# Gated cross-attention, squared-ReLU feed-forward, distance alignment and quantised last layer

A Trainium2 kernel in raw Bass, and a series of changes to it. Each change is traced through the code, then its result is given.

The attention phase handles 32 batches in a software pipeline: each trip of `iteration` works on several batches at once, named by offsets such as `z = i.off(-1)` and `y = i.off(-2)`. Each engine runs its own stream of instructions, and semaphores that are mostly raised once per batch order the streams. The eight PSUM banks are divided into two for `s1`, two for `s2`, one for `oacc` and three for `wb`, and the three `wb` banks serve 18 uses in rotation. The feed-forward part splits its low-rank term in two steps: `low_copy` writes `lowt` from `B_NORMS`, and `low_rank_half` then subtracts on two 32-partition groups before `fc` multiplies by `low2`. The alignment phase and the last layer run after the attention phase.

## The inputs

The reference program's inputs, by name, type and shape:

~~~text
x: float32 [32, 256, 256]
ctx_1024: float32 [32, 256, 256]
g_xattn: float32 [2]
g_ffn: float32 [2]
L0_xattn_wq: float32 [256, 256]
L0_xattn_wk: float32 [256, 256]
L0_xattn_wv: float32 [256, 256]
L0_xattn_wo: float32 [256, 256]
L0_ffn_fast_b: float32 [16, 16]
L0_ffn_w_fc: float32 [1024, 256]
L0_ffn_w_proj: float32 [256, 1024]
L0_ffn_u: float32 [1024, 16]
L0_ffn_v: float32 [16, 256]
L0_ffn_gate: float32 []
L1_ffn_w1: float32 [1024, 256]
L1_ffn_b1: float32 [1024]
L1_ffn_w2: float32 [256, 1024]
L1_ffn_b2: float32 [256]
~~~

## The kernel

This version passes the check below. Parts that the changes do not touch are left out, as marked.

~~~python
from contextlib import ExitStack
import numpy as np
import concourse.bass as bass
from concourse import mybir
F32 = mybir.dt.float32
BF16 = mybir.dt.bfloat16
F16 = mybir.dt.float16
F32R = mybir.dt.float32r
I32 = mybir.dt.int32
ALU = mybir.AluOpType
ACT = mybir.ActivationFunctionType
AX = mybir.AxisListType
P = 128
NB, S, D = 32, 256, 256
NH, DH = 16, 16
F = 1024
RANK = 16
T = S // P
C = D // P
FT = F // P
EPS = 1e-5
BIG = 3.0e38
MAGIC = 12582912.0
RSQRT_SEED = float(0x5F3759DF)
HPG = 4
NG = NH // HPG
HW = P // HPG
NPAIR = 8
Q_PARTS = [0, 1, 0, 1, 2, 0]
K_PARTS = [0, 0, 1, 1, 0, 2]
MAXROW = DH * len(Q_PARTS)
ROWS = 8
NCH = S // ROWS
NBLK = 4
BW = S // NBLK
NSTEP = NCH + NBLK - 1
ND = 4
LEFT = 1024.0
class Batch:
    def __init__(self, half, p):
        self.half, self.p = half, p
        self.n = 2 * half + p
    def off(self, k):
        k += self.p
        return Batch(self.half + k // 2, k % 2)
# ... lines 46 to 56 left out
    def __init__(self, eng, sem):
        self.eng, self.sem, self.base, self.n = eng, sem, 0, 0
    def tick(self, ins):
        self.n += 1
        ins.then_inc(self.sem, 1)
    def link(self, ins):
        self.tick(ins)
        self.hold()
    def hold(self):
        self.eng.wait_ge(self.sem, self.base + self.n)
    def tick_event(self):
        self.n += 1
        self.eng.sem_inc(self.sem, 1)
# ... lines 70 to 75 left out
def attention_phase(nc, io, scr):
    with ExitStack() as ctx:
        def sb(name, shape, dt=F32):
            return ctx.enter_context(nc.sbuf_tensor(name, shape, dt))
        def sem(name):
            return ctx.enter_context(nc.semaphore(name))
# ... lines 82 to 121 left out
        s1 = [ctx.enter_context(nc.psum_tensor(f"s1_{r}", [P, T, S], F32)) for r in range(2)]
        s2 = [ctx.enter_context(nc.psum_tensor(f"s2_{r}", [P, T, S], F32)) for r in range(2)]
        oacc = ctx.enter_context(nc.psum_tensor("oacc", [P, 2, S], F32))
        wb = [ctx.enter_context(nc.psum_tensor(f"wb{r}", [P, 2, S], F32)) for r in range(3)]
        (B_TURN_X, B_KEYS, B_TURN_ON, B_PROJ, B_OUT, B_QUERIES, B_VALUES, B_TURN_Y, B_XH2, B_PRODUCTS, B_NORMS,
         B_TURN_O0, B_FC0, B_FC1, B_FC2, B_MAX, B_FC3, B_TURN_O1) = (wb[u % 3] for u in range(18))
        B_FC, B_TURN_O = (B_FC0, B_FC1, B_FC2, B_FC3), (B_TURN_O0, B_TURN_O1)
        names = ["xhat_t", "q_mm", "k_mm", "v_mm", "max_t", "o_t", "on_t", "wo_mm", "xh2_t",
                 "fc_mm", "pr_mm", "y_t", "bb_mm", "ab_mm", "s1_mm", "s2_mm", "av_mm",
                 "xT_cp", "qh_cp", "kh_cp", "vw_cp", "onT_cp", "x2T_cp", "x2_low", "low_mm", "low_cp", "low_low", "relu", "expd", "o_cp", "yT_cp", "bb_cp",
                 "dist", "aa_sum",
                 "ln1", "q_rem", "k_rem", "maxed", "max_split", "normed", "x1_res", "ln2", "x2_res", "ln3",
                 "d_part",
                 "q_parts_mid", "k_parts_mid", "q_parts", "k_parts", "squared", "sq_high", "sq_low", "y_sq",
                 "q_out", "k_out", "max_in", "x2_out", "d_out", "stats_chain", "norm_chain", "sp_tick", "pool_tick"]
        e = {n: sem(n) for n in names}
        x_in, c_in, xr_in, cT_in, cD_in = (
            [sem(f"{n}{p}") for p in range(2)] for n in ("x_in", "c_in", "xr_in", "cT_in", "cD_in"))
        kq_in = [[sem(f"kq_in{p}_{half}") for half in range(2)] for p in range(2)]
        NQ = len(K_PARTS) + len(Q_PARTS)
        tok = "(t p) d -> p t d"
        feat = "(c p) s -> p c s"
        x_d, c_d, ct_d = io["x"], io["ctx_1024"], io["ctx_T"]
        block = ctx.enter_context(nc.Block())
        def run(iteration, eng, chains=()):
            for n in range(-4, 3):
                iteration(Batch(n // 2, n % 2))
            before = [ch.n for ch in chains]
            iteration(Batch(1, 1))
            start = [ch.n for ch in chains]
            step = [2 * (b - a) for a, b in zip(before, start)]
            with eng.Fori(2, NB // 2 - 2) as h:
                for ch, st in zip(chains, step):
                    ch.base = (h - 2) * st
                iteration(Batch(h, 0))
                iteration(Batch(h, 1))
            for ch, st, a in zip(chains, step, start):
                assert ch.n - a == st
                ch.base = (NB // 2 - 5) * st
            for n in range(NB - 4, NB + 2):
                iteration(Batch(n // 2, n % 2))
        def there(b):
            return not isinstance(b.n, int) or 0 <= b.n < NB
        @block.sync
        def _(sp):
            def w(s, count, most=NB):
                done(sp, e[s] if isinstance(s, str) else s, count, most, e["sp_tick"])
            def load_x(b):
                w("ln1", b.n - 1)
                sp.dma_start(xin[b.p][:], x_d[b.n].rearrange(tok, p=P)).then_inc(x_in[b.p], 16)
            def load_res(b):
                w("x1_res", b.n - 1)
                sp.dma_start(xres[b.p][:], x_d[b.n].rearrange(tok, p=P)).then_inc(xr_in[b.p], 16)
            def load_ctx(b):
                w("aa_sum", T * (b.n - 1), T * NB)
                sp.dma_start(cin[b.p][:], c_d[b.n].rearrange(tok, p=P)).then_inc(c_in[b.p], 16)
            def load_ctx_turned(b):
                w("v_mm", b.n - 1)
                sp.dma_start(cT[b.p][:], ct_d[b.n].rearrange(feat, p=P)).then_inc(cT_in[b.p], 16)
            def load_ctx_products(b):
                w("ab_mm", b.n - 1)
                sp.dma_start(cD[b.p][:], ct_d[b.n].rearrange(feat, p=P)).then_inc(cD_in[b.p], 16)
            def parts_out(b, parts, made, out, dram):
                w(made, b.n + 1)
                for half in range(2):
                    w(kq_in[1 - b.p][half], 16 * NQ * (b.off(-1).half + 1), 16 * NQ * NB)
                sp.dma_start(dram.rearrange("a (m p) t -> p (a m) t", p=P),
                             parts[:].rearrange("p a m t -> p (a m) t")).then_inc(e[out], 16)
            def stack_in(b, half, out, dram, st, order):
                w("s2_mm", NH * (b.n - 2) + NH // 2 * (half + 1), NH * NB)
                w(out, 16 * (b.n + 1), 16 * NB)
                heads = slice(NH // 2 * half, NH // 2 * (half + 1))
                for blk, part in enumerate(order):
                    sp.dma_start(st[b.p][DH * blk:DH * blk + DH, heads, :],
                                 dram[part].rearrange("(h r) t -> r h t", r=DH)[:, heads, :])\
                        .then_inc(kq_in[b.p][half], 16)
            def max_rows(b):
                w("max_split", b.n + 1)
                w("s2_mm", NH * (b.n - 1), NH * NB)
                for part in range(2):
                    sp.dma_start(qst[b.p][MAXROW + part:MAXROW + part + 1, :, :].rearrange("o h (a t) -> o (h a) t", t=P),
                                 nsp[:, part:part + 1, :].rearrange("m o t -> m o t")).then_inc(e["max_in"], 16)
            def store_x2(b):
                w("x2_res", b.n + 1)
                sp.dma_start(scr["x2"][b.n].rearrange(tok, p=P), x2[:]).then_inc(e["x2_out"], 16)
            def store_d(b):
                w("dist", b.n + 1)
                for t in range(T):
                    sp.dma_start(scr["d"].rearrange("k b (t p) c -> p t b k c", p=P)[:, t, b.n, :, :],
                                 dd[:, t, :].rearrange("p (k c) -> p k c", c=BW)).then_inc(e["d_out"], 16)
            def iteration(i):
                s, a, ct, x, z, y = i.off(1), i.off(2), i.off(3), i.off(4), i.off(-1), i.off(-2)
                if there(s):
                    stack_in(s, 1, "k_out", scr["k"], kst, K_PARTS)
                    stack_in(s, 1, "q_out", scr["q"], qst, Q_PARTS)
                if there(x):
                    load_x(x)
                if there(i):
                    load_res(i)
                    load_ctx(i)
                if there(z):
                    load_ctx_products(z)
                if there(a):
                    parts_out(a, kp, "k_parts", "k_out", scr["k"])
                if there(y):
                    store_x2(y)
                if there(ct):
                    load_ctx_turned(ct)
                if there(a):
                    parts_out(a, qp, "q_parts", "q_out", scr["q"])
                    stack_in(a, 0, "k_out", scr["k"], kst, K_PARTS)
                if there(y):
                    store_d(y)
                if there(a):
                    stack_in(a, 0, "q_out", scr["q"], qst, Q_PARTS)
                if there(s):
                    max_rows(s)
# ... lines 239 to 242 left out
        def _(pe):
            def w(s, count, most=NB):
                done(pe, e[s] if isinstance(s, str) else s, count, most)
            def transposes(dst, src):
                for c in range(C):
                    for t in range(T):
                        last = pe.transpose(dst[:, c, t * P:t * P + P], src[:, t, c * P:c * P + P], ident[:])
                return last
# ... lines 251 to 256 left out
            def turn_x(b):
                w("ln1", b.n + 1)
                w("max_split", b.n - 1), w("xT_cp", b.n)
                transposes(B_TURN_X, xhat).then_inc(e["xhat_t"], 1)
            def keys(b):
                w(cT_in[b.p], 16 * (b.half + 1), 16 * NB)
                w("relu", 4 * (b.n - 3), 4 * NB), w("kh_cp", b.n), w("k_rem", b.n)
                project(B_KEYS, wkT, cT[b.p], "k_mm")
            def turn_on(b):
                w("normed", 2 * (b.n + 1), 2 * NB)
                transposes(B_TURN_ON, on).then_inc(e["on_t"], 1)
# ... lines 268 to 285 left out
            def queries(b):
                w("xT_cp", b.n + 1)
                w("onT_cp", b.n - 2), w("qh_cp", b.n), w("q_rem", b.n)
                project(B_QUERIES, wqT, xT, "q_mm")
# ... lines 290 to 307 left out
            def max_transpose(b):
                w("maxed", NH * (b.n + 1), NH * NB)
                w("relu", 4 * (b.n - 2) + 1, 4 * NB), w("vw_cp", b.n + 1)
                pe.transpose(B_MAX[0:2 * NH, 0, 0:P], nmax[:], ident[:]).then_inc(e["max_t"], 1)
# ... lines 312 to 321 left out
                w("expd", NH * b.n + HPG * (g + 1), NH * NB)
                if g == 0:
                    w("vw_cp", b.n + 1)
                w("o_cp", NG * b.n + g, NG * NB)
                for t in range(T):
                    for j in range(HPG):
                        last = pe.matmul(oacc[HW * j:HW * j + HW, g % 2, :], vw[b.p][:, t, HPG * g + j, :],
                                         pt[(HPG * g + j) % (2 * HPG)][:, t, :],
                                         start=(t == 0), stop=(t == T - 1))
                last.then_inc(e["av_mm"], 1)
            def turn_o(b, half):
                w("o_cp", NG * b.n + 2 * half + 2, NG * NB)
                if half == 0:
                    w("x2T_cp", b.n), w("x2_low", b.n), w("qh_cp", b.n + 3), w("q_rem", b.n + 3)
                else:
                    w("relu", 4 * (b.n - 1) + 3, 4 * NB), w("normed", 2 * b.n + 1, 2 * NB)
                for g in range(2):
                    for t in range(T):
                        last = pe.transpose(B_TURN_O[half][:, t, g * P:g * P + P],
                                            osb[:, 2 * half + g, t * P:t * P + P], ident[:])
                last.then_inc(e["o_t"], 1)
            def turn_y(b):
                w("ln3", b.n + 1)
                w("x1_res", b.n + 2)
                transposes(B_TURN_Y, yn).then_inc(e["y_t"], 1)
            def turn_xh2(b):
                w("ln2", b.n + 1)
                w("qh_cp", b.n + 4), w("q_rem", b.n + 4)
                transposes(B_XH2, xh2).then_inc(e["xh2_t"], 1)
            def products(b):
                w("yT_cp", b.n + 1), w(cD_in[b.p], 16 * (b.half + 1), 16 * NB)
                w("vw_cp", b.n + 4)
                for t in range(T):
                    for c in range(C):
                        last = pe.matmul(B_PRODUCTS[:, t, :], cD[b.p][:, c, t * P:t * P + P], yT[:, c, :],
                                         start=(c == 0), stop=(c == C - 1))
                last.then_inc(e["ab_mm"], 1)
            def row_norms(b):
                w("y_sq", b.n + 1)
                for c in range(C):
                    last = pe.matmul(B_NORMS[:, 0, :], ones[:], ysq[:, c, :], start=(c == 0), stop=(c == C - 1))
                last.then_inc(e["bb_mm"], 1)
            def low_rank(b):
                w("x2T_cp", b.n + 1), w("x2_low", b.n + 1)
                w("x1_res", b.n + 1), w("low_low", b.n)
                for c in range(C):
                    pe.matmul(B_NORMS[:, 1, :], low1[:, c, :], x2h[:, c, :], start=(c == 0), stop=False)
                    last = pe.matmul(B_NORMS[:, 1, :], low1[:, c, :], x2l[:, c, :], start=False, stop=(c == C - 1))
                last.then_inc(e["low_mm"], 1)
            def fc(b, k):
                if k == 0:
                    w("x2T_cp", b.n + 1), w("x2_low", b.n + 1), w("low_low", b.n + 1), w("low_cp", b.n + 1)
                    w("d_part", b.n), w("vw_cp", b.n + 3)
                elif k == 1:
                    w("bb_cp", b.n)
                elif k == 2:
                    w("normed", 2 * (b.n + 1) + 1, 2 * NB)
                else:
                    w("relu", 4 * b.n + 2, 4 * NB)
                for j in range(2):
                    f = 2 * k + j
                    for c in range(C):
                        pe.matmul(B_FC[k][:, j, :], wfcT[:, c, f * P:f * P + P], x2l[:, c, :], start=(c == 0), stop=False)
                        pe.matmul(B_FC[k][:, j, :], wfcT[:, c, f * P:f * P + P], x2h[:, c, :], start=False, stop=False)
                    last = pe.matmul(B_FC[k][:, j, :], low2[:, f * P:f * P + P], lowt[:], start=False, stop=True)
                last.then_inc(e["fc_mm"], 1)
            def iteration(i):
                s, a, z, y = i.off(1), i.off(2), i.off(-1), i.off(-2)
                if there(a):
                    turn_x(a)
                    keys(a)
                if there(z):
                    turn_on(z)
                if there(s):
                    scores1(s, 0, 2)
                if there(y):
                    proj(y, 0)
                if there(s):
                    scores1(s, 2, 4)
                if there(i):
                    scores2(i, 0, 2)
                if there(y):
                    proj(y, 1)
                if there(s):
                    scores1(s, 4, 6)
                if there(i):
                    scores2(i, 2, 4)
                if there(z):
                    out_proj(z)
                if there(a):
                    queries(a)
                if there(i):
                    values(i, 0)
                    scores2(i, 4, 6)
                if there(s):
                    values_proj(s)
                    scores1(s, 6, 8)
                if there(i):
                    scores2(i, 6, 8)
                    values(i, 1)
                if there(y):
                    turn_y(y)
                if there(z):
                    turn_xh2(z)
                if there(y):
                    products(y)
                    row_norms(y)
                if there(z):
                    low_rank(z)
                if there(i):
                    scores2(i, 8, 10)
                if there(s):
                    scores1(s, 8, 10)
                if there(i):
                    turn_o(i, 0)
                if there(z):
# ... lines 438 to 457 left out
                if there(s):
                    max_transpose(s)
                if there(z):
                    fc(z, 3)
                if there(i):
                    turn_o(i, 1)
            run(iteration, pe)
        @block.scalar
        def _(act):
            def w(s, count, most=NB):
                done(act, e[s] if isinstance(s, str) else s, count, most)
            def xT_copy(b):
                w("xhat_t", b.n + 1), w("q_mm", b.n)
                act.activation(xT[:], B_TURN_X[:], ACT.Copy).then_inc(e["xT_cp"], 1)
            def kh_copy(b):
                w("k_mm", b.n + 1), w("k_out", 16 * b.n, 16 * NB)
                act.activation(kp[:, 0, :, :], B_KEYS[:], ACT.Copy).then_inc(e["kh_cp"], 1)
            def qh_copy(b):
                w("q_mm", b.n + 1), w("q_out", 16 * b.n, 16 * NB)
                act.activation(qp[:, 0, :, :], B_QUERIES[:], ACT.Copy, scale=1.0 / 16).then_inc(e["qh_cp"], 1)
            def middle_part(b, rem, r, parts, s):
                w(rem, b.n + 1)
                act.activation(parts[:, 1, :, :], r[:], ACT.Copy).then_inc(e[s], 1)
            def onT_copy(b):
                w("on_t", b.n + 1), w("wo_mm", b.n)
                act.activation(onT[:], B_TURN_ON[:], ACT.Copy).then_inc(e["onT_cp"], 1)
            def values_copy(b):
                w("v_mm", b.n + 1), w("av_mm", NG * (b.n - 1), NG * NB)
                for t in range(T):
                    last = act.activation(vw[b.p][:, t, :, 0:DH], B_VALUES[:, t, :].rearrange("p (h m) -> p h m", m=DH),
                                          ACT.Copy)
                last.then_inc(e["vw_cp"], 1)
            def exps(b, lo, hi):
                for h in range(lo, hi):
                    w("s2_mm", NH * b.n + h + 1, NH * NB)
                    w("av_mm", NG * b.n + h // HPG - 1, NG * NB)
                    act.activation(pt[h % (2 * HPG)][:], s2[h % 2][:], ACT.Exp).then_inc(e["expd"], 1)
            def copy_group(b, g):
                w("av_mm", NG * b.n + g + 1, NG * NB)
                w("o_t", 2 * (b.n - 1) + g // 2 + 1, 2 * NB)
                act.activation(osb[:, g, :], oacc[:, g % 2, :], ACT.Copy).then_inc(e["o_cp"], 1)
            def yT_copy(b):
                w("y_t", b.n + 1), w("ab_mm", b.n), w("y_sq", b.n)
                act.activation(yT[:], B_TURN_Y[:], ACT.Copy).then_inc(e["yT_cp"], 1)
            def xh2_copy(b):
                w("xh2_t", b.n + 1), w("fc_mm", 4 * b.n, 4 * NB)
                act.activation(x2h[:], B_XH2[:], ACT.Copy).then_inc(e["x2T_cp"], 1)
            def low_copy(b):
                w("low_mm", b.n + 1), w("fc_mm", 4 * b.n, 4 * NB)
                act.activation(lowt[:], B_NORMS[:, 1, :], ACT.Copy).then_inc(e["low_cp"], 1)
            def bb_copy(b):
                w("bb_mm", b.n + 1), w("low_mm", b.n + 2), w("d_part", b.n)
                act.activation(bbs[:], B_NORMS[:, 0, :], ACT.Copy).then_inc(e["bb_cp"], 1)
            def relu(b, k):
                w("fc_mm", 4 * b.n + k + 1, 4 * NB)
                w("squared", 4 * b.n + k - 1, 4 * NB)
                for j in range(2):
                    last = act.activation(rl[:, k % 2, j, :], B_FC[k][:, j, :], ACT.Relu,
                                          scale=fscl[:, 2 * k + j:2 * k + j + 1])
                last.then_inc(e["relu"], 1)
                w("relu", 4 * b.n + k + 1, 4 * NB)
                if k == 0:
                    w("pr_mm", b.n)
                act.activation(r2h[:, 2 * k:2 * k + 2, :], rl[:, k % 2], ACT.Square).then_inc(e["sq_high"], 1)
            def ctx_squares(b):
                w(c_in[b.p], 16 * (b.half + 1), 16 * NB)
                w("dist", b.n - 1)
                for t in range(T):
                    w("aa_sum", T * b.n + t, T * NB)
                    act.activation(junk[:], cin[b.p][:, t, :], ACT.Square, accum_out=aa[b.p][:, t:t + 1])\
                        .then_inc(e["aa_sum"], 1)
            def distance(b):
                w("d_part", b.n + 1), w("d_out", 16 * T * b.n, 16 * T * NB)
                w("aa_sum", T * (b.n + 1), T * NB)
                for t in range(T):
                    last = act.activation(dd[:, t, :], dt_[:, t, :], ACT.Relu, bias=aa[b.p][:, t:t + 1])
                last.then_inc(e["dist"], 1)
            def iteration(i):
                s, a, z, y = i.off(1), i.off(2), i.off(-1), i.off(-2)
                if there(a):
                    xT_copy(a)
                    kh_copy(a)
                if there(z):
                    onT_copy(z)
                if there(a):
                    middle_part(a, "k_rem", kr, kp, "k_parts_mid")
                if there(z):
                    ctx_squares(z)
                if there(i):
                    exps(i, 0, 4)
                if there(a):
                    qh_copy(a)
                if there(i):
                    copy_group(i, 0)
                    exps(i, 4, 6)
                if there(a):
                    middle_part(a, "q_rem", qr, qp, "q_parts_mid")
                if there(s):
                    values_copy(s)
                if there(i):
                    exps(i, 6, 8)
                    copy_group(i, 1)
                if there(y):
                    yT_copy(y)
                if there(z):
                    xh2_copy(z)
                if there(y):
                    bb_copy(y)
                if there(z):
                    low_copy(z)
                if there(i):
                    exps(i, 8, 10)
                if there(z):
                    relu(z, 0)
                if there(y):
                    distance(y)
                if there(i):
                    exps(i, 10, 12)
                if there(z):
                    relu(z, 1)
                if there(i):
                    exps(i, 12, 14)
                    copy_group(i, 2)
                    exps(i, 14, 16)
                if there(z):
                    relu(z, 2)
                if there(i):
                    copy_group(i, 3)
                if there(z):
                    relu(z, 3)
            run(iteration, act)
        @block.vector
        def _(v):
            sc, nc_ = Chain(v, e["stats_chain"]), Chain(v, e["norm_chain"])
            def w(s, count, most=NB):
                done(v, e[s] if isinstance(s, str) else s, count, most)
            def stats(src, slot):
                for t in range(T):
                    sc.tick(v.bn_stats(ln_st[:, T * slot + t, :], src[:, t, :]))
            def aggregate(lo, hi):
                sc.hold()
                sc.tick_event()
                for col in range(T * lo, T * hi):
                    sc.tick(v.bn_aggr(ln_mv[:, col, :], ln_st[:, col, :]))
                sc.hold()
            def apply_norm(dst, src, s, slot):
                for t in range(T):
                    col = T * slot + t
                    last = v.tensor_scalar(dst[:, t, :], src[:, t, :], ln_mv[:, col, 0:1],
                                           ln_y[:, col:col + 1], ALU.subtract, ALU.mult)
                last.then_inc(e[s], 1)
            def x_stats(b):
                w(x_in[b.p], 16 * (b.half + 1), 16 * NB)
                stats(xin[b.p], 0)
            def ln1(b):
                w("xhat_t", b.n)
                apply_norm(xhat, xin[b.p], "ln1", 0)
            def split_max(b):
                w("max_t", b.n + 1), w("max_in", 32 * b.n, 32 * NB)
                sc.link(v.tensor_copy(nsp[:, 0, :], B_MAX[0:2 * NH, 0, 0:P]))
                v.tensor_tensor(nsp[:, 1, :], B_MAX[0:2 * NH, 0, 0:P], nsp[:, 0, :], ALU.subtract)\
                    .then_inc(e["max_split"], 1)
            def k_remainder(b):
                w("k_mm", b.n + 1), w("kh_cp", b.n + 1), w("k_parts", b.n)
                v.tensor_tensor(kr[:], B_KEYS[:], kp[:, 0, :, :], ALU.subtract).then_inc(e["k_rem"], 1)
            def q_remainder(b):
                w("q_mm", b.n + 1), w("qh_cp", b.n + 1), w("q_parts", b.n)
                v.scalar_tensor_tensor(qr[:], B_QUERIES[:], 1.0 / 16, qp[:, 0, :, :], ALU.mult, ALU.subtract)\
                    .then_inc(e["q_rem"], 1)
            def residual1(b):
                w("wo_mm", b.n + 1), w(xr_in[b.p], 16 * (b.half + 1), 16 * NB)
                w("x2_res", b.n - 1)
                v.scalar_tensor_tensor(x1[b.p][:], B_OUT[:], gates[:, 0:1], xres[b.p][:], ALU.mult, ALU.add)\
                    .then_inc(e["x1_res"], 1)
                w("x1_res", b.n + 1)
                stats(x1[b.p], 1)
            def ln2(b):
                w("xh2_t", b.n)
                apply_norm(xh2, x1[b.p], "ln2", 1)
            def low_squares(b, k):
                w("squared", 4 * b.n + k + 1, 4 * NB), w("sq_high", 4 * b.n + k + 1, 4 * NB)
                if k == 0:
                    w("pr_mm", b.n)
                v.tensor_tensor(r2l[:, 2 * k:2 * k + 2, :], r2[:], r2h[:, 2 * k:2 * k + 2, :], ALU.subtract)\
                    .then_inc(e["sq_low"], 1)
            def low_half(b):
                w("xh2_t", b.n + 1), w("x2T_cp", b.n + 1), w("fc_mm", 4 * b.n, 4 * NB)
                v.tensor_tensor(x2l[:], B_XH2[:], x2h[:], ALU.subtract).then_inc(e["x2_low"], 1)
            def low_rank_half(b):
                w("low_mm", b.n + 1), w("low_cp", b.n + 1)
                for q in (1, 3):
                    rows = slice(32 * q, 32 * q + 32)
                    last = v.tensor_tensor(lowt[rows, :], B_NORMS[rows, 1, :], lowt[rows, :], ALU.subtract)
                last.then_inc(e["low_low"], 1)
            def residual2(b):
                w("pr_mm", b.n + 1), w("x2_out", 16 * b.n, 16 * NB)
                nc_.link(v.tensor_tensor(x2[:], B_PROJ[:], gpr[:], ALU.mult))
                v.tensor_tensor(x2[:], x2[:], x1[b.p][:], ALU.add)\
                    .then_inc(e["x2_res"], 1)
                w("x2_res", b.n + 1)
                stats(x2, 2)
            def ln3(b):
                w("y_t", b.n)
                apply_norm(yn, x2, "ln3", 2)
            def maxima(b, lo, hi):
                for h in range(lo, hi):
                    w("s1_mm", NH * b.n + h + 1, NH * NB)
                    if h == 0:
                        w("max_t", b.n)
                    v.tensor_reduce(nmax[:, T * h:T * h + T], s1[h % 2][:], AX.X, ALU.max, negate=True)\
                        .then_inc(e["maxed"], 1)
            def distance_part(b):
                w("ab_mm", b.n + 1), w("bb_cp", b.n + 1), w("dist", b.n)
                for t in range(T):
                    last = v.scalar_tensor_tensor(dt_[:, t, :], B_PRODUCTS[:, t, :], -2.0, bbs[:], ALU.mult, ALU.add)
                last.then_inc(e["d_part"], 1)
            def normalise(b, half):
                w("o_t", 2 * b.n + half + 1, 2 * NB), w("normed", 2 * b.n + half, 2 * NB)
                o = B_TURN_O[half][:].rearrange("p t (h m) -> p t h m", m=HW)
                nc_.link(v.reciprocal(rs[:], o[:, :, :, DH]))
                w("on_t", b.n)
                v.tensor_tensor(on[:, :, half * P:half * P + P].rearrange("p t (h m) -> p t h m", m=DH),
                                o[:, :, :, 0:DH], rs[:].unsqueeze(3).broadcast_to((P, T, NH // 2, DH)), ALU.mult)\
                    .then_inc(e["normed"], 1)
            def iteration(i):
                s, a, nx, z, y = i.off(1), i.off(2), i.off(3), i.off(-1), i.off(-2)
                if there(a):
                    k_remainder(a)
                if there(nx):
                    x_stats(nx)
                if there(s):
                    maxima(s, 0, 4)
                if there(y):
                    residual2(y)
                if there(s):
                    maxima(s, 4, 6)
                if there(z):
                    residual1(z)
                slots = [k for k, b in enumerate((nx, z, y)) if there(b)]
                if slots:
                    aggregate(slots[0], slots[-1] + 1)
                    c = slice(T * slots[0], T * (slots[-1] + 1))
                    vv, yy, aa_ = ln_v[:, c], ln_y[:, c], ln_a[:, c]
                    nc_.link(v.tensor_scalar(vv, ln_mv[:, c, 1], EPS, None, ALU.add))
                    newton_rsqrt(v, nc_, vv, yy, aa_)
                if there(y):
                    ln3(y)
                if there(z):
                    ln2(z)
                if there(a):
                    q_remainder(a)
                if there(nx):
                    ln1(nx)
                if there(s):
                    maxima(s, 6, 8)
                if there(z):
                    low_half(z)
                    low_rank_half(z)
                if there(y):
                    distance_part(y)
                if there(s):
                    maxima(s, 8, 10)
                if there(i):
                    normalise(i, 0)
                if there(s):
                    maxima(s, 10, 12)
                if there(z):
                    low_squares(z, 0)
                if there(s):
                    maxima(s, 12, 14)
                if there(z):
                    low_squares(z, 1)
                if there(s):
                    maxima(s, 14, 16)
                    split_max(s)
                if there(z):
                    low_squares(z, 2)
                if there(i):
                    normalise(i, 1)
                if there(z):
                    low_squares(z, 3)
            run(iteration, v, (sc, nc_))
        @block.gpsimd
        def _(pool):
            def w(s, count, most=NB):
                done(pool, e[s], count, most, e["pool_tick"])
            def parts(b, made, r, pt_):
                w(made + "_mid", b.n + 1)
                pool.tensor_tensor(pt_[:, 2, :, :], r[:], pt_[:, 1, :, :], ALU.subtract).then_inc(e[made], 1)
# ... lines 747 to 752 left out
            def y_squares(b):
                w("yT_cp", b.n + 1), w("bb_mm", b.n)
                pool.tensor_tensor(ysq[:], yT[:], yT[:], ALU.mult).then_inc(e["y_sq"], 1)
            def iteration(i):
                a, z, y = i.off(2), i.off(-1), i.off(-2)
                if there(a):
                    parts(a, "k_parts", kr, kp)
                    parts(a, "q_parts", qr, qp)
                if there(y):
                    y_squares(y)
                if there(z):
                    squares(z)
            run(iteration, pool)
def setup_weights(nc, io, o):
    with ExitStack() as ctx:
        def sb(name, shape, dt=F32):
            return ctx.enter_context(nc.sbuf_tensor(name, shape, dt))
        def sem(name):
            return ctx.enter_context(nc.semaphore(name))
# ... lines 772 to 779 left out
        ps = [ctx.enter_context(nc.psum_tensor(f"su{r}", [P, 4 * P], F32)) for r in range(6)]
# ... lines 781 to 814 left out
        def _(act):
            act.wait_ge(small, 96)
            act.activation(o["gates"][:], gin[:, 0:4], ACT.Tanh).then_inc(tanhd, 1)
            act.wait_ge(tanhd, 1)
# ... lines 819 to 910 left out
def alignment_phase(nc, io, scr, vin, vout):
    with ExitStack() as ctx:
        def sb(name, shape, dt=F32):
            return ctx.enter_context(nc.sbuf_tensor(name, shape, dt))
        def sem(name):
            return ctx.enter_context(nc.semaphore(name))
# ... lines 917 to 929 left out
        gate = [ctx.enter_context(nc.psum_tensor(f"gate{p}", [P, ROWS, BW], F32)) for p in range(2)]
        diff = [ctx.enter_context(nc.psum_tensor(f"diff{p}", [P, ROWS, BW], F32)) for p in range(2)]
        ps = [ctx.enter_context(nc.psum_tensor(f"pp{r}", [P, 512], F32)) for r in range(4)]
# ... lines 933 to 939 left out
        def live(s):
            return [k for k in range(NBLK) if 0 <= s - k < NCH]
        def quad(k):
            return slice(NB * k, NB * k + NB)
        def loaded(s):
            return 16 * sum(len(live(x)) for x in range(s % ND, s + 1, ND))
        def stored(s):
            return 16 * sum(len(live(x)) for x in range(s % 2, s + 1, 2))
# ... lines 948 to 993 left out
            def root(s):
                act.wait_ge(d_in[s % ND], loaded(s))
                act.activation(dist[s % ND][:], dist[s % ND][:], ACT.Sqrt).then_inc(rooted, 1)
            def exchange(s):
                act.wait_ge(chained, s + 1)
                for k in range(NBLK - 1):
                    last = act.activation(cost[1 - s % 2][quad(k + 1), :, 0:1], cost[s % 2][quad(k), :, BW:BW + 1], ACT.Copy)
                last.then_inc(exchanged, 1)
# ... lines 1002 to 1121 left out
def last_layer_phase(nc, io, scr, vin, vout, out):
    with ExitStack() as ctx:
        def sb(name, shape, dt=F32):
            return ctx.enter_context(nc.sbuf_tensor(name, shape, dt))
        def sem(name):
            return ctx.enter_context(nc.semaphore(name))
# ... lines 1128 to 1155 left out
        pe_x = ctx.enter_context(nc.psum_tensor("pe_x", [P, T, D], F32))
        pt_x = ctx.enter_context(nc.psum_tensor("pt_x", [P, C + 1, S], BF16))
        ph = [ctx.enter_context(nc.psum_tensor(f"ph{t}", [P, F], F32)) for t in range(T)]
        pt_h = ctx.enter_context(nc.psum_tensor("pt_h", [P, FT, P], BF16))
        po = ctx.enter_context(nc.psum_tensor("po", [P, T, D], F32))
# ... lines 1161 to 1170 left out
        FIRST, LAST = -6, NB + 2
        def there(n):
            return 0 <= n < NB
        @block.sync
        def _(sp):
            def w(s, count):
                if count > 0:
                    sp.wait_ge(e[s], count)
# ... lines 1179 to 1183 left out
            def store(n):
                w("x4_res", n + 1)
                sp.dma_start(out[n].rearrange(tok, p=P), xo[n % 2][:]).then_inc(o_out[n % 2], 16)
# ... lines 1187 to 1195 left out
            def w(s, count):
                if count > 0:
                    pe.wait_ge(e[s], count)
# ... lines 1199 to 1248 left out
            def w(s, count):
                if count > 0:
                    act.wait_ge(e[s], count)
            def gelu(n, t):
                w("h_mm", 2 * n + t + 1), w("h_scaled", 2 * (n - 2) + t + 1)
                act.activation(gl[n % 2][t][:], ph[t][:], ACT.Gelu, scale=backx[n % 4][:, t:t + 1])\
                    .then_inc(e["gelu"], 1)
# ... lines 1256 to 1265 left out
            def round_x(n):
                w("x_scaled", n + 1), w("xq_t", n)
                act.activation(xq[:, :, 0:D], xr[:], ACT.Copy, bias=-MAGIC).then_inc(e["x_round"], 1)
            def xqT_copy(n):
                w("xq_t", n + 1), w("h_mm", 2 * n)
                act.activation(xqT[:], pt_x[:], ACT.Copy).then_inc(e["xqT_cp"], 1)
            def hqT_copy(n, t):
                w("hq_t", 2 * n + t + 1), w("o_mm", n)
                act.activation(hqT[t][:], pt_h[:], ACT.Copy).then_inc(e["hqT_cp"], 1)
# ... lines 1275 to 1297 left out
            def w(s, count):
                if count > 0:
                    pool.wait_ge(e[s], count)
# ... lines 1301 to 1314 left out
            def round_h(n, t):
                w("h_scaled", 2 * n + t + 1), w("hq_t", 2 * (n - 2) + t + 1)
                pool.tensor_scalar(hq[n % 2][t][:], hr_[t][:], -MAGIC, 1.0, ALU.add, ALU.mult)\
                    .then_inc(e["h_round"], 1)
# ... lines 1319 to 1331 left out
            def w(s, count):
                if count > 0:
                    v.wait_ge(e[s], count)
# ... lines 1335 to 1346 left out
            def stats(n, t):
                w("x3_res", n + 1)
                ce.tick(v.bn_stats(st[:, t, :], x3[:, t, :]))
            def aggregate(n):
                ce.hold()
                for t in range(T):
                    ce.tick(v.bn_aggr(mv[:, t, :], st[:, t, :]))
            def centre(n, t):
                ce.tick(v.tensor_scalar(xc[n % 2][:, t, :], x3[:, t, :], mv[:, t, 0:1], None, ALU.subtract))
            def x_variance(n):
                ce.tick(v.tensor_scalar(var[n % 2][:, 0:T], mv[:, :, 1], 1.0 + EPS, EPS * EPS, ALU.mult, ALU.add))
            def x_maxima(n):
                ce.hold()
                ce.tick(v.tensor_reduce(amax[n % 2][:, 0:T], xc[n % 2][:], AX.X, ALU.max, apply_absolute_value=True))
# ... lines 1361 to 1484 left out
def setup_last_weights(nc, io, o):
    with ExitStack() as ctx:
        def sb(name, shape, dt=F32):
            return ctx.enter_context(nc.sbuf_tensor(name, shape, dt))
        def sem(name):
            return ctx.enter_context(nc.semaphore(name))
# ... lines 1491 to 1496 left out
        ps = [ctx.enter_context(nc.psum_tensor(f"sl{r}", [P, P], BF16)) for r in range(2)]
        tot = ctx.enter_context(nc.psum_tensor("tot", [P, 512], F32))
# ... lines 1499 to 1535 left out
        def _(act):
            act.wait_ge(loaded, 80)
            act.activation(o["gates"][:], gin[:], ACT.Tanh).then_inc(tanhd, 1)
            act.wait_ge(tanhd, 1)
# ... lines 1540 to 1575 left out
def build(nc, io, out):
    scr = {
        "q": nc.dram_tensor("q_parts_dram", (3, D, S), BF16).ap(),
        "k": nc.dram_tensor("k_parts_dram", (3, D, S), BF16).ap(),
        "x2": nc.dram_tensor("x2_dram", (NB, S, D), F32).ap(),
        "d": nc.dram_tensor("dist_dram", (NBLK, NB, S, BW), F32).ap(),
    }
    attention_phase(nc, io, scr)
    with nc.sbuf_tensor("vin", [P, T, NB], F32) as vin, nc.sbuf_tensor("vout", [P, T, NB], F32) as vout:
        alignment_phase(nc, io, scr, vin, vout)
        last_layer_phase(nc, io, scr, vin, vout, out)
_TURNED = ['L0_xattn_wq', 'L0_xattn_wk', 'L0_xattn_wv', 'L0_xattn_wo', 'L0_ffn_fast_b']
_INS = ['x', 'ctx_1024', 'g_xattn', 'g_ffn', 'L0_xattn_wq', 'L0_xattn_wk', 'L0_xattn_wv', 'L0_xattn_wo',
        'L0_ffn_fast_b', 'L0_ffn_w_fc', 'L0_ffn_w_proj', 'L0_ffn_u', 'L0_ffn_v', 'L0_ffn_gate',
        'L1_ffn_w1', 'L1_ffn_b1', 'L1_ffn_w2', 'L1_ffn_b2']
def kernel(**inputs):
# ... lines 1592 to 1597 left out
    for name in _INS:
# ... lines 1599 to 1604 left out
        io[name] = nc.dram_tensor(f"in_{name}_dram", a.shape, _mybir.dt.from_np(a.dtype), kind="ExternalInput").ap()
    turned = _np.ascontiguousarray(_np.swapaxes(inputs['ctx_1024'], 1, 2))
    arrays["in_ctx_T_dram"] = turned
    io["ctx_T"] = nc.dram_tensor("in_ctx_T_dram", turned.shape, _mybir.dt.from_np(turned.dtype),
                                 kind="ExternalInput").ap()
    out = nc.dram_tensor("out_0_dram", (NB, S, D), F32, kind="ExternalOutput").ap()
# ... lines 1611 to 1614 left out
~~~

## The check

Each version is built for the chip and then run in the instruction-level simulator with its race detector on. The run must end, and the outputs must be finite and agree with the reference within bounds. A version can fail by a data race (a PSUM bank conflict among them), a semaphore race, a deadlock, NaN or inf, wrong values, a read of memory that it has not written, or a refusal by the build. The simulator fills memory that was never written with NaN and refuses most reads of bytes that still belong to an earlier tile.

## Change 1, to the kernel above

~~~diff
--- before.py
+++ after.py
@@ -370,7 +370,7 @@
                 last.then_inc(e["low_mm"], 1)
             def fc(b, k):
                 if k == 0:
-                    w("x2T_cp", b.n + 1), w("x2_low", b.n + 1), w("low_low", b.n + 1), w("low_cp", b.n + 1)
+                    w("x2T_cp", b.n + 1), w("x2_low", b.n + 1)
                     w("d_part", b.n), w("vw_cp", b.n + 3)
                 elif k == 1:
                     w("bb_cp", b.n)
@@ -383,6 +383,8 @@
                     for c in range(C):
                         pe.matmul(B_FC[k][:, j, :], wfcT[:, c, f * P:f * P + P], x2l[:, c, :], start=(c == 0), stop=False)
                         pe.matmul(B_FC[k][:, j, :], wfcT[:, c, f * P:f * P + P], x2h[:, c, :], start=False, stop=False)
+                    if f == 0:
+                        w("low_low", b.n + 1), w("low_cp", b.n + 1)
                     last = pe.matmul(B_FC[k][:, j, :], low2[:, f * P:f * P + P], lowt[:], start=False, stop=True)
                 last.then_inc(e["fc_mm"], 1)
             def iteration(i):
@@ -561,10 +563,10 @@
                     yT_copy(y)
                 if there(z):
                     xh2_copy(z)
+                if there(z):
+                    low_copy(z)
                 if there(y):
                     bb_copy(y)
-                if there(z):
-                    low_copy(z)
                 if there(i):
                     exps(i, 8, 10)
                 if there(z):
~~~

The waits on `low_low` and `low_cp` in `fc` move from before its first matmul to just before the `f == 0` matmul that reads `lowt`, and the scalar engine now issues `low_copy` ahead of `bb_copy`. Two things are to be checked: whether `bb_copy` and `low_rank_half` never access the `B_NORMS` bank at once, and whether every `low2` matmul reads `lowt` only after `low_rank_half` finishes.

`B_NORMS` is entry 10 of its list, so it is `wb[1]`: 2 × 256 fp32 values, 2048 bytes per partition, one bank. `bb_copy(y)` reads half 0 on all 128 partitions, and `low_rank_half(z)` reads half 1 on partitions 32–63 and 96–127. Let z be batch 1 and y batch 0. The vector engine waits for `low_mm` and `low_cp` at 2. `low_copy(z)` raises `low_cp` to 2 with `bb_copy(y)` queued behind it, and `bb_copy(y)` needs only `bb_mm` at 1 and `low_mm` at 2. The vector wait on `bb_cp` for y, in `distance_part(y)`, comes after `low_rank_half(z)`. Both engines may therefore read partitions 32–63 of the bank together. The Trainium skill's page "PSUM — Partial Sum Buffer" counts this as a collision, reads and disjoint columns included.

In `fc`, `f = 2 * k + j` is 0 only in the k = 0 call, which `relu` counts first. The moved waits precede all eight `low2` matmuls of a batch, so reads of `lowt` stay ordered. The bank does not.

Verdict: it fails with a data race.

Result: the version failed with a data race.

~~~text
PsumBankConflict: PSUM bank conflict (core 0): DVE READ(wb1) and the earlier Activation READ(wb1) both use PSUM bank 6, partitions 32-63, and nothing orders them: the earlier instruction is Activation instruction #108 and engine DVE is only synchronized with Activation instructions through #107. Two engines may not access one 2048-byte PSUM bank within the same 32-partition quadrant at the same time, reads included and whether or not their bytes overlap (here partitions 0-127 on Activation and 32-63 on DVE): the bank is one single-ported RAM per partition and the hardware does not arbitrate. On trn2 the NEFF runs to completion and NRT reports TRAINIUM_NC_ERROR_TYPE_PSUM_COLLISION (NRT_EXEC_COMPLETED_WITH_ERR, code 1004), a colliding read can return corrupted data and a colliding Activation or DVE write is mostly dropped; measured for every pairing of a PE write, an Activation read or write and a DVE read or write in one block, clean across quadrants and across banks. Order the two with a semaphore wait, or put them on different banks. (neuron-cc's scheduler fences such pairs, in a pass concourse does not run; Tile serializes the accesses to each PSUM bank.)
[cut]
~~~

## Change 2, to the kernel above

~~~diff
--- before.py
+++ after.py
@@ -370,7 +370,7 @@
                 last.then_inc(e["low_mm"], 1)
             def fc(b, k):
                 if k == 0:
-                    w("x2T_cp", b.n + 1), w("x2_low", b.n + 1), w("low_low", b.n + 1), w("low_cp", b.n + 1)
+                    w("x2T_cp", b.n + 1), w("x2_low", b.n + 1)
                     w("d_part", b.n), w("vw_cp", b.n + 3)
                 elif k == 1:
                     w("bb_cp", b.n)
@@ -383,6 +383,8 @@
                     for c in range(C):
                         pe.matmul(B_FC[k][:, j, :], wfcT[:, c, f * P:f * P + P], x2l[:, c, :], start=(c == 0), stop=False)
                         pe.matmul(B_FC[k][:, j, :], wfcT[:, c, f * P:f * P + P], x2h[:, c, :], start=False, stop=False)
+                    if f == 0:
+                        w("low_low", b.n + 1), w("low_cp", b.n + 1)
                     last = pe.matmul(B_FC[k][:, j, :], low2[:, f * P:f * P + P], lowt[:], start=False, stop=True)
                 last.then_inc(e["fc_mm"], 1)
             def iteration(i):
@@ -644,7 +646,7 @@
                 w("xh2_t", b.n + 1), w("x2T_cp", b.n + 1), w("fc_mm", 4 * b.n, 4 * NB)
                 v.tensor_tensor(x2l[:], B_XH2[:], x2h[:], ALU.subtract).then_inc(e["x2_low"], 1)
             def low_rank_half(b):
-                w("low_mm", b.n + 1), w("low_cp", b.n + 1)
+                w("low_mm", b.n + 1), w("low_cp", b.n + 1), w("bb_cp", b.n)
                 for q in (1, 3):
                     rows = slice(32 * q, 32 * q + 32)
                     last = v.tensor_tensor(lowt[rows, :], B_NORMS[rows, 1, :], lowt[rows, :], ALU.subtract)
~~~

The waits on `low_low` and `low_cp` in `fc` move to just before the `f == 0` matmul that reads `lowt`, and `low_rank_half` gains a wait for `bb_cp` to reach `b.n`. Two things are to be checked: whether every `low2` matmul reads `lowt` only after `low_copy` and `low_rank_half` finish, and whether `bb_cp` reaches `b.n` without depending on that `low_rank_half`.

`f = 2 * k + j` is 0 once per batch, in the k = 0 call, which `relu` counts first with `4 * b.n + k + 1`. The moved pair precedes the first of eight `low2` matmuls; the four matmuls ahead of it read `x2l` and `x2h` and write `B_FC0`, which is `wb[0]`, and the waits kept at the head, on `x2T_cp`, `x2_low`, `d_part` and `vw_cp`, cover these. The k = 1 call, whose `B_FC1` is `wb[1]` like `B_NORMS`, still comes after the pair. `low_cp` rises once per batch, and `low_low` once, on the second subtraction (q = 3), so `b.n + 1` on both means `lowt` is complete. The next `low_copy` waits for `fc_mm` at `4 * b.n`, raised by the last `low2` matmul of each call, so overwriting is ordered too.

`bb_cp` reaches `b.n` when `bb_copy` of batch `b.n - 1` ends. That call waits for `bb_mm` at `b.n`, `low_mm` at `b.n + 1` and `d_part` at `b.n - 1`. `low_rank` supplies the second and asks for `low_low` only at `b.n`; `distance_part` of an earlier trip supplies the third. None needs `low_low` at `b.n + 1`. `bb_copy(y)` also precedes `low_copy(z)` on the scalar engine's strict FIFO, so the wait is met once `low_cp` is, and no circle forms.

Verdict: it passes the check.

Result: the version passed the check.

## Change 3, on top of change 2

~~~diff
--- before.py
+++ after.py
@@ -370,7 +370,7 @@
                 last.then_inc(e["low_mm"], 1)
             def fc(b, k):
                 if k == 0:
-                    w("x2T_cp", b.n + 1), w("x2_low", b.n + 1)
+                    w("x2T_cp", b.n + 1), w("x2_low", b.n + 1), w("low_low", b.n + 1), w("low_cp", b.n + 1)
                     w("d_part", b.n), w("vw_cp", b.n + 3)
                 elif k == 1:
                     w("bb_cp", b.n)
@@ -563,10 +563,10 @@
                     yT_copy(y)
                 if there(z):
                     xh2_copy(z)
+                if there(z):
+                    low_copy(z)
                 if there(y):
                     bb_copy(y)
-                if there(z):
-                    low_copy(z)
                 if there(i):
                     exps(i, 8, 10)
                 if there(z):
~~~

The waits on `low_low` and `low_cp` return to the head of `fc` while the later pair stays, and the scalar engine now issues `low_copy` ahead of `bb_copy`. Two things are to be checked: whether the `bb_cp` wait in `low_rank_half` keeps its `B_NORMS` read apart from that of `bb_copy`, and whether the waits among `fc`, `low_rank_half` and `bb_copy` form no cycle.

Let z be batch b and y batch b − 1. The scalar queue holds `low_copy(z)` and then `bb_copy(y)`, so `low_cp` at b + 1 says nothing about `bb_copy(y)`. `bb_cp` rises once per `bb_copy`, on its completion, and `bb_copy(y)` brings it to b. `w("bb_cp", b.n)` in `low_rank_half(z)` stands before its first subtraction, so that scalar read of `wb[1]` has ended. The scalar engine's next read there, `relu(z, 1)`, needs `fc_mm` at 4b + 2, and `fc` starts only once `low_low` is b + 1. The reads are apart on both sides.

`fc` with k = 0 waits for `low_rank_half(z)`, which waits for `low_mm` at b + 1, `low_copy(z)` and `bb_copy(y)`. `low_copy(z)` needs `fc_mm` at 4b, from earlier batches. `bb_copy(y)` needs `bb_mm` at b, `low_mm` at b + 1 and `d_part` at b − 1, from an earlier trip. `low_rank(z)` asks for `low_low` only at b, and no `fc` call precedes it in its `iteration`. `x2_low` comes from `low_half(z)`, issued ahead of `low_rank_half(z)`. The chain never returns to `fc`.

Verdict: it passes the check.

Result: the version passed the check.
